# A change to a kernel

A Trainium2 kernel in raw Bass. Each change is traced through the code before it is run; then its result is given, and at the end why.

## The inputs

From the reference program:

~~~python
kernel_name = 'mk_gnn_ffn_d1_gnn_r8_7a94a8'
_drawn_inputs = setup_inputs
def setup_inputs(seed: int=0):
    np.random.seed(seed)
    _w = jnp.asarray
    def _rec_inputs():
        import jax
        import jax.numpy as jnp
        _gk = jax.random.key(seed)
        x = -0.0003713 + 1 * jax.random.normal(jax.random.fold_in(_gk, 1), (6250, 256), jnp.float32)
        src = jax.random.randint(jax.random.fold_in(_gk, 2), (100000,), 0, 6250, jnp.int32)
        dst = jnp.minimum((6250 * jax.random.uniform(jax.random.fold_in(_gk, 3), (100000,)) ** 2.0).astype(jnp.int32), 49999)
        _o = jnp.argsort(dst, stable=True)
        src = src[_o]
        dst = dst[_o]
        return (x, src, dst)
    x, src, dst = _rec_inputs()
    def _L0_gnn_setup():
        import jax, jax.numpy as jnp
        import numpy as np
        N, E, D_IN, D_OUT = (6250, 200000, 256, 256)
        key = jax.random.key(seed)
        k1, k2, k3, k4, k5, k6 = jax.random.split(key, 6)
        x = jax.random.normal(k1, (N, D_IN), dtype=jnp.float32)
        edge_index = jax.random.randint(k2, (2, E), 0, N, dtype=jnp.int64)
        s = 1.0 / np.sqrt(D_IN)
        W1 = jax.random.uniform(k3, (D_OUT, D_IN), minval=-s, maxval=s, dtype=jnp.float32)
        b1 = jax.random.uniform(k4, (D_OUT,), minval=-s, maxval=s, dtype=jnp.float32)
        W2 = jax.random.uniform(k5, (D_OUT, D_IN), minval=-s, maxval=s, dtype=jnp.float32)
        b2 = jax.random.uniform(k6, (D_OUT,), minval=-s, maxval=s, dtype=jnp.float32)
        return {'x': x, 'W1': W1, 'b1': b1, 'W2': W2, 'b2': b2, 'edge_index': edge_index}
    _L0_gnn_all = _L0_gnn_setup()
    _L0_gnn_in = {k: v for k, v in _L0_gnn_all.items() if k in ('W1', 'b1', 'W2', 'b2')}
    del _L0_gnn_all
    def _L0_ffn_setup():
        import jax, jax.numpy as jnp
        import numpy as np
        B, S, D, H, E, K = (8, 1024, 256, 1024, 8, 2)
        key = jax.random.key(seed)
        ks = jax.random.split(key, 7)
        s_in = 1.0 / np.sqrt(D)
        s_hid = 1.0 / np.sqrt(H)
        return {'x': jax.random.normal(ks[0], (B, S, D), dtype=jnp.float32), 'Wg': jax.random.uniform(ks[1], (E, D), jnp.float32, -s_in, s_in), 'bg': jax.random.uniform(ks[2], (E,), jnp.float32, -s_in, s_in), 'W1': jax.random.uniform(ks[3], (E, H, D), jnp.float32, -s_in, s_in), 'b1': jax.random.uniform(ks[4], (E, H), jnp.float32, -s_in, s_in), 'W2': jax.random.uniform(ks[5], (E, D, H), jnp.float32, -s_hid, s_hid), 'b2': jax.random.uniform(ks[6], (E, D), jnp.float32, -s_hid, s_hid)}
    _L0_ffn_all = _L0_ffn_setup()
    _L0_ffn_in = {k: v for k, v in _L0_ffn_all.items() if k in ('Wg', 'bg', 'W1', 'b1', 'W2', 'b2')}
    del _L0_ffn_all
    return {'x': x, 'src': src, 'dst': dst, 'L0_gnn_W1': _L0_gnn_in['W1'], 'L0_gnn_b1': _L0_gnn_in['b1'], 'L0_gnn_W2': _L0_gnn_in['W2'], 'L0_gnn_b2': _L0_gnn_in['b2'], 'L0_ffn_Wg': _L0_ffn_in['Wg'], 'L0_ffn_bg': _L0_ffn_in['bg'], 'L0_ffn_W1': _L0_ffn_in['W1'], 'L0_ffn_b1': _L0_ffn_in['b1'], 'L0_ffn_W2': _L0_ffn_in['W2'], 'L0_ffn_b2': _L0_ffn_in['b2']}
def setup_inputs(seed=0):
    import zlib
    import numpy as np
    out = dict(_drawn_inputs(seed))
    spreads = {}
    factors = {'L0_ffn_b1': 6.405, 'L0_ffn_b2': 5.036}
    for name, (base, spread) in spreads.items():
        noise = np.random.default_rng([zlib.crc32(name.encode()), seed]).standard_normal(out[name].shape)
        drawn = base * np.exp(spread * noise) if base else spread * noise
        out[name] = jnp.asarray(drawn.astype(out[name].dtype))
    for name, factor in factors.items():
        out[name] = (out[name] * factor).astype(out[name].dtype)
    return out
~~~

## The kernel

This version passes the check below. Parts that the changes do not touch are left out, as marked.

~~~python
from contextlib import ExitStack
import concourse.bass as bass
from concourse import mybir
ALU = mybir.AluOpType
ACT = mybir.ActivationFunctionType
AX = mybir.AxisListType
F32 = mybir.dt.float32
F16 = mybir.dt.float16
I32 = mybir.dt.int32
U16 = mybir.dt.uint16
ENG = mybir.EngineType
P = 128
N = 6250
D = 256
DK = D // P
H = 1024
HB = H // P
E = 8
K = 2
EDGES = 100000
NT = -(-N // P)
TAIL = N - (NT - 1) * P
U = 7
NB = NT // U
NP = NT * P
W = D + 1
EPS = 1e-5
EP = 125
EC = EDGES // EP
COLS = [229, 278, 293]
def most_blocks(n, buckets, size):
    return (n + buckets * (size - 1)) // size
R = 16
CH = [-(-most_blocks(EP * c, NT, P) // R) * R for c in COLS]
CH0 = [sum(CH[:g]) for g in range(len(CH))]
NCH = sum(CH)
CMAX, CHMAX = max(COLS), max(CH)
PER = [32, 24, 20]
RB = 13
RT = -(-NT // RB)
LOOPED = [c // p * p for c, p in zip(COLS, PER)]
NPS = 4
T = 256
TT = T // P
TILES = most_blocks(K * N, E, T)
TILES += TILES % 2
SLOTS = TILES * T
SC = SLOTS // P
RING = 4
COLS_E = K * NT
PER_E = 12
class Count:
    def __init__(self):
        self.at = 0
        self.k = 0
    def enter(self, i, per, first=0):
        self.before, self.per = self.at + self.k, per
        self.at, self.k = self.before + (i - first) * per, 0
    def leave(self, trips):
        assert self.k == self.per
        self.at, self.k = self.before + trips * self.per, 0
    def value(self):
        return self.at + self.k
    def up(self):
        self.k += 1
        return self.value()
def gnn_moe(nc, x, src, dst, gw1t, gw2t, gb1, gb2, wgt, bg, w1, b1, w2, b2, out):
    ytab = nc.dram_tensor("ytab", [NP, D], F32, kind="Internal").ap()
    xtab = nc.dram_tensor("xtab", [NP, D], F32, kind="Internal").ap()
    ztab = nc.dram_tensor("ztab", [K * N + SLOTS, D], F32, kind="Internal").ap()
    with ExitStack() as ctx:
        def sb(name, shape, dt=F32):
            return ctx.enter_context(nc.sbuf_tensor(name, shape, dt))
        def sem(name):
            return ctx.enter_context(nc.semaphore(name))
        bank = [ctx.enter_context(nc.psum_tensor(f"bank{i}", [P, 512], F32)) for i in range(8)]
        ident = sb("ident", [P, P])
        ones = sb("ones", [P, P])
        before = sb("before", [P, P])
        iota = sb("iota", [P, P])
# ... lines 81 to 86 left out
        agg = sb("agg", [P, NT * W])
# ... lines 88 to 100 left out
        rowidx = sb("rowidx", [P, NCH], I32)
        minus = sb("minus", [P, NCH])
        offs = sb("offs", [1, NCH], I32)
        stage = sb("stage", [P, R], I32)
        away = sb("away", [P, 2, P])
        onehot = sb("onehot", [P, NPS, P])
        tot = sb("tot", [P, NT])
        nbuck = sb("nbuck", [P, 4])
        nbuck_i = sb("nbuck_i", [P, 2], I32)
        diag = sb("diag", [P, NT])
        base = sb("base", [P, len(COLS), RT * RB])
        ge = sb("ge", [P, CHMAX])
        zeros = sb("zeros", [P, CMAX], F16)
# ... lines 114 to 120 left out
        texp = sb("texp", [1, TILES], I32)
# ... lines 122 to 125 left out
        def take(n, dt=F32):
            a = room[0]
            room[0] += n
            assert room[0] <= 10752
            v = arena[:, a:a + n]
            return v if dt is F32 else v.bitcast(dt)
        rows = take(R * W).rearrange("p (r w) -> p r w", w=W)
        src_i, dst_i = take(EC, I32), take(EC, I32)
        blk16 = take(EC // 2, F16)
        val1, val2 = take(EC), take(EC)
        pos, pos_c, pos_q = take(CMAX), take(CMAX), take(CMAX)
        tmp_i = take(EC, I32)
        inb = take(U * (CMAX + CMAX % 2) // 2, U16).rearrange("p (u c) -> p u c", u=U)
        room[0] = 0
        score = take(NT * E).rearrange("p (t e) -> p t e", e=E)
        sel = [take(NT * E).rearrange("p (t e) -> p t e", e=E) for _ in range(3)]
        cum = take(E * NT).rearrange("p (e t) -> p e t", t=NT)
        prod = take(NT * E).rearrange("p (t e) -> p t e", e=E)
        top = take(K * NT).rearrange("p (k t) -> p k t", k=K)
# ... lines 145 to 157 left out
        xgT = xnT[:, 0:4, :].rearrange("p (b k) n -> p b k n", b=2)
        ysb = yout[:, 0:4, :].rearrange("p (b n) d -> p b n d", b=2)
        z = [w1b.rearrange("p b k h -> p b (k h)")[:, :, 0:U * D].rearrange("p b (u d) -> p b u d", d=D),
             w2b.rearrange("p b k d -> p b (k d)")[:, :, 0:U * D].rearrange("p b (u d) -> p b u d", d=D)]
        G = range(len(COLS))
        s_const, s_tail0, s_x, s_edge, s_w = (sem(n) for n in ("consts", "tail_zeroed", "x_in", "edges_in", "weights_in"))
        s_prep = sem("values_ready")
        s_tot = [sem(f"totals{g}") for g in G] + [sem("totals_e")]
        s_nb = [sem(f"counted{g}") for g in G] + [sem("counted_e")]
        s_nch = [sem(f"rounded{g}") for g in G] + [sem("rounded_e")]
        s_sc = [sem(f"starts{g}") for g in G] + [sem("starts_e")]
        s_dg = [sem(f"spread{g}") for g in G] + [sem("spread_e")]
        s_bs = [sem(f"bases{g}") for g in G] + [sem("bases_e")]
        s_qc = [sem(f"onehots{g}") for g in G] + [sem("onehots_e")]
        s_val = [sem(f"scaled{g}") for g in G] + [sem("scaled_e")]
# ... lines 173 to 177 left out
        s_v = sem("vector_steps")
# ... lines 179 to 181 left out
        s_gate, s_gadd, s_texp = sem("gates_done"), sem("gates_read"), sem("tile_experts")
# ... lines 183 to 196 left out
        def aggregate(eng, trip, begin, ranks=None, placed=lambda g: None):
            for g in G:
                begin(g)
                lo, hi = CH0[g] // R, (CH0[g] + CH[g]) // R
                if g == 0:
                    trip(0, True)
                    lo = 1
                if g + 1 < len(COLS):
                    if ranks:
                        ranks(g + 1, lo, RT)
                    else:
                        with eng.Fori(lo, lo + RT) as i:
                            trip(i, False)
                    lo += RT
                    trip(lo, False, g + 1, 0, True)
                    m = LOOPED[g + 1] // PER[g + 1]
                    with eng.Fori(1, m) as t:
                        trip(lo + t, False, g + 1, t, False)
                    trip(lo + m, False, g + 1, m, False)
                    lo += m + 1
                    placed(g + 1)
                if lo < hi:
                    with eng.Fori(lo, hi) as i:
                        trip(i, False)
        def shared(g, u):
            return g > 0 and u % 2 == 1
        def token_columns(eng, column):
            for u in range(PER_E):
                column(0, u, True)
            with eng.Fori(1, COLS_E // PER_E) as t:
                for u in range(PER_E):
                    column(t, u, False)
            for u in range(COLS_E % PER_E):
                column(COLS_E // PER_E, u, False)
        def columns_of(g, t, r, parts):
            k = min(PER[g], COLS[g] - t * PER[g]) if isinstance(t, int) else PER[g]
            return range(r * k // parts, (r + 1) * k // parts)
        block = ctx.enter_context(nc.Block())
        @block.sync
        def _(sp):
# ... lines 237 to 278 left out
            for b in range(2):
                sp.wait_ge(s_sc2[b], 16 * TT * TILES // 2)
            sp.wait_ge(s_fo, TILES)
            for i in range(NB):
                b = i % 2
# ... lines 284 to 292 left out
            for i in range(NB):
# ... lines 294 to 297 left out
                if full < U:
                    a += full * P
                    sp.dma_start(out[a:N, :], node[0:TAIL, NT - 1, :]).then_inc(s_out, 16)
            sp.wait_ge(s_out, 16 * (NB + 1))
        @block.gpsimd
        def _(pool):
            pool.memset(node[:, NT - 1, :], 0.0).then_inc(s_tail0, 1)
            pool.memset(ones[:, :], 1.0).then_inc(s_const, 1)
            pool.iota(iota[:, :], pattern=[[1, P]], base=0, channel_multiplier=0, allow_small_or_imprecise_dtypes=True).then_inc(s_const, 1)
            pool.iota(iota_q[:, :], pattern=[[1, P]], base=0, channel_multiplier=0, allow_small_or_imprecise_dtypes=True).then_inc(s_const, 1)
            pool.iota(iota_c[:, :], pattern=[[1, CHMAX]], base=0, channel_multiplier=0, allow_small_or_imprecise_dtypes=True).then_inc(s_const, 1)
            pool.iota(part[:, :], pattern=[[1, 1]], base=0, channel_multiplier=1, allow_small_or_imprecise_dtypes=True).then_inc(s_const, 1)
            pool.memset(zero16[:, :], 0.0).then_inc(s_const, 1)
            pool.memset(eps[:, :], EPS).then_inc(s_const, 1)
            pool.wait_ge(s_const, 7)
            pool.affine_select(out=ident[:, :], in_=ones[:, :], compare_op=ALU.is_equal, fill=0.0, base=0,
                               pattern=[[-1, P]], channel_multiplier=1).then_inc(s_const, 1)
            pool.affine_select(out=before[:, :], in_=ones[:, :], compare_op=ALU.is_gt, fill=0.0, base=0,
                               pattern=[[1, P]], channel_multiplier=-1).then_inc(s_const, 1)
            pool.iota(down[:, :], pattern=[[-1, E]], base=E, channel_multiplier=0, allow_small_or_imprecise_dtypes=True).then_inc(s_const, 1)
            pool.memset(agg[:, :], 0.0).then_inc(s_const, 1)
            pool.memset(rows[:, :, D:W], 1.0).then_inc(s_const, 1)
            pool.memset(zeros[:, :], 0.0).then_inc(s_const, 1)
            pool.memset(base[:, :, :], 0.0).then_inc(s_const, 1)
            pool.wait_ge(s_w, 16 * 6)
            pool.tensor_tensor(gb[:, 0], gb[:, 0], gb[:, 1], ALU.add).then_inc(s_const, 1)
            pool.wait_ge(s_const, 15)
            with pool.Fori(0, NB) as i:
                pool.wait_ge(s_xn, i * U + U)
                pool.tensor_tensor(node[:, bass.ds(i * U, U), :], node[:, bass.ds(i * U, U), :],
                                   gb[:, 0:1, :].to_broadcast([P, U, D]), ALU.add).then_inc(s_bias, 1)
            pool.wait_ge(s_yst, 16 * NB)
            def gathers(i, first):
                for h in range(2):
                    if not first:
                        pool.wait_ge(s_agg, (i - 1) * R + (h + 1) * (R // 2))
                    pool.tensor_copy(stage[:, h * (R // 2):(h + 1) * (R // 2)],
                                     rowidx[:, bass.ds(i * R + h * (R // 2), R // 2)]).then_inc(s_stage, 1)
                    pool.wait_ge(s_stage, i * 2 + h + 1)
                    pool.sem_inc(s_pass)
                    for r in range(h * (R // 2), (h + 1) * (R // 2)):
                        pool.indirect_dma_start(out=rows[:, r, 0:D], out_offset=None, in_=ytab[:, :],
                                                in_offset=bass.IndirectOffsetOnAxis(ap=stage[:, r:r + 1], axis=0)).then_inc(s_row[r], 16)
# ... lines 341 to 348 left out
            for u in range(U):
                pool.wait_ge(s_xst[u], 16 * NB)
            pool.wait_ge(s_tr2, NT)
            def fetch(j, b, wait):
                pool.wait_ge(s_gst, j + 1)
                if wait:
                    pool.wait_ge(s_ft, j - 1)
                pool.sem_inc(s_pass)
                for n in range(TT):
                    pool.indirect_dma_start(out=xg[:, b, n, :], out_offset=None, in_=xtab[:, :],
                                            in_offset=bass.IndirectOffsetOnAxis(ap=gstage[:, b, n:n + 1], axis=0)).then_inc(s_g2[b], 16)
            def deliver(j, b):
                pool.wait_ge(s_sst, j + 1)
                pool.wait_ge(s_fo, j + 1)
                pool.sem_inc(s_pass)
                for n in range(TT):
                    pool.indirect_dma_start(out=ztab[:, :], out_offset=bass.IndirectOffsetOnAxis(ap=sstage[:, b, n:n + 1], axis=0),
                                            in_=ysb[:, b, n, :], in_offset=None).then_inc(s_sc2[b], 16)
# ... lines 367 to 375 left out
        def _(act):
            act.wait_ge(s_const, 7)
            def moments(s_pass1, s_pass2, s_done):
                for s_sq in (s_pass1, s_pass2):
                    with act.Fori(0, NB) as i:
                        for u in range(U):
                            t = bass.ds(i * U + u, 1)
                            row = node[:, t, :].rearrange("p a d -> p (a d)")
                            if s_sq is s_pass1:
                                act.activation(xn[:, u, :], row, ACT.Copy, accum_out=total[:, t]).then_inc(s_sq, 1)
                            else:
                                act.activation(xn[:, u, :], row, ACT.Square, bias=less_mean[:, t], accum_out=square[:, t]).then_inc(s_sq, 1)
                        act.wait_ge(s_sq, i * U + U)
                    if s_sq is s_pass1:
                        act.activation(less_mean[:, :], total[:, :], ACT.Copy, scale=-1.0 / D).then_inc(s_pass1, 1)
                        act.wait_ge(s_pass1, NT + 1)
                act.activation(std[:, :], square[:, :], ACT.Sqrt, bias=eps[:, 0:1], scale=1.0 / D).then_inc(s_done, 1)
            act.wait_ge(s_x, 16 * 5)
            moments(s_mv[0], s_mv[1], s_std)
            def scaled(g, c, u, lanes, values, first):
                act.wait_ge(s_qc[g], 2 * c + 1)
                if not (first and u < RING):
                    act.wait_ge(s_pl[g], c - RING + 1)
                k = u % RING
                for which in range(2 if shared(g, u) else 1):
                    ins = act.activation(val[0:lanes, k, which, :], ohq[0:lanes, k, :], ACT.Copy, scale=values[which])
                ins.then_inc(s_val[g], 1)
            def column(g, t, u, first):
                c = t * PER[g] + u
                at = bass.ds(c + sum(COLS[:g]), 1)
                scaled(g, c, u, EP, (val1[0:EP, at], val2[0:EP, at]), first)
            def last_columns(g):
                for c in range(LOOPED[g], COLS[g]):
                    column(g, 0, c, False)
            def linear_out(i, first):
                for u in range(U + 1):
                    if u < U:
                        act.wait_ge(s_tr, i * U + u + 1)
                        act.activation(xnT[:, u, :], bank[u % 2][:, 0:D], ACT.Copy).then_inc(s_xT, 1)
                    if u > 0:
                        act.wait_ge(s_mm, i * U + u)
                        if u == 1 and not first:
                            act.wait_ge(s_yst, i * 16)
                        act.activation(yout[:, u - 1, :], bank[6 + (u - 1) % 2][:, 0:D], ACT.Copy).then_inc(s_y, 1)
                    for k in columns_of(0, i, u, U + 1):
                        column(0, i, k, first)
# ... lines 422 to 425 left out
            def one_hots(i, first, g=None, t=None, first_t=False):
                for r in range(R):
                    c = i * R + r
                    for a in ([0, 1] if r == 0 else [r + 1] if r + 1 < R else []):
                        if not (first and a < 2):
                            act.wait_ge(s_oh, i * R + a - 1)
                        act.activation(away[:, a % 2, :], iota[:, :], ACT.Abs, bias=minus[:, bass.ds(i * R + a, 1)]).then_inc(s_away, 1)
                    act.wait_ge(s_away, c + 1)
                    if not (first and r < NPS):
# ... lines 435 to 453 left out
            def gate_transposes(i):
                for u in range(U):
                    act.wait_ge(s_tr2, i * U + u + 1)
                    act.activation(xnT[:, u, :], bank[u % 2][:, 0:D], ACT.Copy).then_inc(s_xT2, 1)
# ... lines 458 to 465 left out
            def token_column(t, u, first):
                one = bass.ds(t * PER_E + u, 1)
                scaled(g, t * PER_E + u, u, P, (tok_v1[:, one], tok_v2[:, one]), first)
            token_columns(act, token_column)
            act.wait_ge(s_route, 1)
            def gstaging(j, b, wait):
                if wait:
                    act.wait_ge(s_ft, j - 1)
                act.activation(gstage[:, b], gidx[:, bass.ds(j * TT, TT)], ACT.Copy).then_inc(s_gst, 1)
            def relu(j, b, first):
                if first:
                    act.activation(sstage[:, b], sidx[:, j * TT:(j + 1) * TT], ACT.Copy).then_inc(s_sst, 1)
                else:
                    act.wait_ge(s_sc2[b], (i_half[0]) * 16 * TT)
                    act.activation(sstage[:, b], sidx[:, bass.ds(j * TT, TT)], ACT.Copy).then_inc(s_sst, 1)
                act.wait_ge(s_w1[b], (i_half[0] + 1) * 32)
                for m in range(HB):
                    act.wait_ge(s_fh, j * HB + m + 1)
                    if not (first and j == 0) and m == 0:
                        act.wait_ge(s_fy, j)
                    act.activation(hT[:, m, :], bank[1 + m % 4][:, 0:T], ACT.Relu, bias=b1b[:, b, m:m + 1]).then_inc(s_fr, 1)
            i_half = [0]
            for j in range(2):
# ... lines 489 to 496 left out
                    gstaging(i * 2 + b + 2, b, True)
            i_half[0] = TILES // 2 - 1
            for b in range(2):
                relu(TILES - 2 + b, b, False)
        @block.tensor
        def _(pe):
            pe.wait_ge(s_const, 15)
            def transposes(i, u, s_in, s_done, s_free):
                pe.wait_ge(s_in, i * U + u + 1)
                back = 1 if u == 0 else 3 if u == 1 else 2
                if not (isinstance(i, int) and u < 2):
                    pe.wait_ge(s_free, i * U + u - back + 1)
                for k in range(DK):
                    mm = pe.transpose(bank[u % 2][:, k * P:(k + 1) * P], xn[:, u, k * P:(k + 1) * P], ident[:, :])
                mm.then_inc(s_done, 1)
            def bucket_sums(g, lanes, nb):
                pe.wait_ge(s_tot[g], NB if g < len(CH) else 1)
                pe.matmul(bank[6][0:nb, 0:1], tot[0:lanes, 0:nb], ones[0:lanes, 0:1], start=True, stop=True).then_inc(s_nb[g], 1)
                pe.wait_ge(s_nch[g], 1)
                pe.matmul(bank[6][0:nb, 0:1], before[0:nb, 0:nb], nbuck[0:nb, 1:2], start=True, stop=True).then_inc(s_sc[g], 1)
                pe.wait_ge(s_dg[g], 1)
                pe.matmul(bank[6][0:lanes, 0:nb], before[0:lanes, 0:lanes], tot[0:lanes, 0:nb], start=True, stop=False)
                pe.matmul(bank[6][0:lanes, 0:nb], ones[0:nb, 0:lanes], diag[0:nb, 0:nb], start=False, stop=True)
                n = CH[g] if g < len(CH) else TILES
                pe.matmul(bank[7][0:1, 0:n], ones[0:nb, 0:1], ge[0:nb, 0:n], start=True, stop=True).then_inc(s_bs[g], 1)
            def place_ends(g, lanes, n, start):
                for v in range(2):
                    mm = pe.matmul(bank[4 + v][:, 0:n], zero16[0:lanes, :], iota_c[0:lanes, 0:n], start=start, stop=not start)
                if not start:
                    mm.then_inc(s_pl[g], 1)
            def place(g, lanes, c, u, n):
                pe.wait_ge(s_qc[g], 2 * c + 2)
                pe.wait_ge(s_val[g], c + 1)
                for v in range(2):
                    mm = pe.matmul(bank[4 + v][:, 0:n], val[0:lanes, u % RING, v, :], ohc[0:lanes, u % RING, 0:n],
                                   start=False, stop=False, skip_group_check=True)
                mm.then_inc(s_pl[g], 1)
            for g in G:
                bucket_sums(g, EP, NT)
            place_ends(0, EP, CH[0], True)
            def linear(i):
                for u in range(U + 1):
                    if u < U:
                        transposes(i, u, s_xn, s_tr, s_xT)
                    if u > 0:
                        m = u - 1
                        pe.wait_ge(s_xT, i * U + m + 1)
                        back = 1 if m == 0 else 3 if m == 1 else 2
                        if not (isinstance(i, int) and m < 2):
                            pe.wait_ge(s_y, i * U + m - back + 1)
                            pe.wait_ge(s_add, i * U + m - back + 1)
                        for half, b in enumerate((2, 6)):
                            for k in range(DK):
                                mm = pe.matmul(bank[b + m % 2][:, 0:D], xnT[:, m, k * P:(k + 1) * P], gw[:, half, k, :],
                                               start=(k == 0), stop=(k == DK - 1))
                        mm.then_inc(s_mm, 1)
                    for k in columns_of(0, i, u, U + 1):
                        place(0, EP, i * PER[0] + k, k, CH[0])
# ... lines 555 to 560 left out
            def multiply(i, first, g=None, t=None, first_t=False):
# ... lines 562 to 564 left out
                for r in range(R):
# ... lines 566 to 568 left out
                    if not (first and r < NPS):
                        pe.wait_ge(s_sum, n - NPS + 1)
                    pe.matmul(bank[r % NPS][:, 0:W], onehot[:, r % NPS, :], rows[:, r, :], start=True, stop=True).then_inc(s_agg, 1)
                    if g is not None:
                        for u in columns_of(g, t, r, R):
# ... lines 574 to 599 left out
            def turn(j, b, half, first):
                pe.wait_ge(s_g2[b], (half + 1) * 16 * TT)
                if not first:
                    pe.wait_ge(s_fx, j)
                for k in range(DK):
                    for n in range(TT):
                        mm = pe.transpose(bank[0][:, k * T + n * P:k * T + (n + 1) * P], xg[:, b, n, k * P:(k + 1) * P], ident[:, :])
                mm.then_inc(s_ft, 1)
            def hidden(j, b, half):
                pe.wait_ge(s_fx, j + 1)
                pe.wait_ge(s_w1[b], (half + 1) * 32)
                for m in range(HB):
                    if not (isinstance(j, int) and j == 0 and m < 4):
                        pe.wait_ge(s_fr, j * HB + m - 3)
                    for k in range(DK):
                        mm = pe.matmul(bank[1 + m % 4][:, 0:T], w1b[:, b, k, m * P:(m + 1) * P], xgT[:, b, k, :],
                                       start=(k == 0), stop=(k == DK - 1))
                    mm.then_inc(s_fh, 1)
            def output(j, b, half, first):
                pe.wait_ge(s_w2[b], (half + 1) * 32)
                if not first:
                    pe.wait_ge(s_fo, j - 1)
                for n in range(TT):
                    for m in range(HB):
                        if n == 0:
                            pe.wait_ge(s_fr, j * HB + m + 1)
                        mm = pe.matmul(bank[5 + b][:, n * D:(n + 1) * D], hT[:, m, n * P:(n + 1) * P], w2b[:, b, m, :],
                                       start=(m == 0), stop=(m == HB - 1))
                mm.then_inc(s_fy, 1)
# ... lines 629 to 648 left out
        def _(v):
            n = Count()
            def step(ins):
                ins.then_inc(s_v, 1)
                v.wait_ge(s_v, n.up())
            v.wait_ge(s_edge, 32)
            v.wait_ge(s_const, 15)
            s_, d_, t_ = src_i[0:EP, :], dst_i[0:EP, :], tmp_i[0:EP, :]
            step(v.tensor_scalar(t_, s_, 7, None, ALU.logical_shift_right))
            step(v.tensor_copy(blk16[0:EP, :], t_))
            step(v.tensor_scalar(t_, s_, P - 1, None, ALU.bitwise_and))
            step(v.tensor_scalar(s_, d_, 7, 7, ALU.bitwise_and, ALU.logical_shift_left))
            step(v.tensor_tensor(val2[0:EP, :], t_, s_, ALU.add))
            step(v.tensor_scalar(t_, d_, 3, None, ALU.logical_shift_right))
            v.tensor_scalar(val1[0:EP, :], t_, 1.0, None, ALU.add).then_inc(s_prep, 1)
            def bucket_starts(g, lanes, nb, size, shift):
                v.wait_ge(s_nb[g], 1)
                step(v.tensor_scalar(nbuck_i[0:nb, 0:1], bank[6][0:nb, 0:1], float(size - 1), None, ALU.add))
                step(v.tensor_scalar(nbuck_i[0:nb, 1:2], nbuck_i[0:nb, 0:1], shift, None, ALU.logical_shift_right))
                v.tensor_copy(nbuck[0:nb, 1:2], nbuck_i[0:nb, 1:2]).then_inc(s_nch[g], 1)
                v.wait_ge(s_sc[g], 1)
                step(v.tensor_copy(nbuck[0:nb, 2:3], bank[6][0:nb, 0:1]))
                v.tensor_scalar(diag[0:nb, 0:nb], ident[0:nb, 0:nb], nbuck[0:nb, 2:3], float(size), ALU.mult, ALU.mult)
                m = CH[g] if g < len(CH) else TILES
                v.tensor_scalar(ge[0:nb, 0:m], iota_c[0:nb, 0:m], nbuck[0:nb, 2:3], None, ALU.is_ge).then_inc(s_dg[g], 1)
                v.wait_ge(s_bs[g], 1)
                step(v.tensor_scalar(base[0:lanes, g % len(CH), 0:nb], bank[6][0:lanes, 0:nb], -1.0, None, ALU.add))
            def totals(g):
                c0, C = sum(COLS[:g]), COLS[g]
                with v.Fori(0, NB) as i:
                    for u in range(U):
                        ins = v.tensor_scalar(inb[0:EP, u, 0:C], blk16[0:EP, c0:c0 + C], iota[0:EP, bass.ds(i * U + u, 1)], None,
                                              ALU.is_equal, ALU.add, accum_out=tot[0:EP, bass.ds(i * U + u, 1)])
                    ins.then_inc(s_tot[g], 1)
                    v.wait_ge(s_tot[g], i + 1)
                bucket_starts(g, EP, NT, P, 7)
                step(v.tensor_scalar(offs[0:1, CH0[g]:CH0[g] + CH[g]], bank[7][0:1, 0:CH[g]], -1.0, float(W), ALU.add, ALU.mult))
            def ranks(g, i):
                c0, C = sum(COLS[:g]), COLS[g]
                began = n.value()
                done = {}
                def part_of(r):
                    if r < RB:
                        v.wait_ge(s_v, done["copied", r - 3] if r > 2 else began)
                        v.tensor_scalar(inb[0:EP, r % 3, 0:C], blk16[0:EP, c0:c0 + C], iota[0:EP, bass.ds(i * RB + r, 1)], None,
                                        ALU.is_equal).then_inc(s_v, 1)
                        done["compared", r] = n.up()
                    if 2 <= r < RB + 2:
                        u = r - 2
                        v.wait_ge(s_v, done["scanned", u])
                        v.sem_inc(s_pass)
                        v.copy_predicated(pos[0:EP, 0:C], inb[0:EP, u % 3, 0:C], bank[6 + u % 2][0:EP, 0:C]).then_inc(s_v, 1)
                        done["copied", u] = n.up()
                    if 1 <= r < RB + 1:
                        u = r - 1
                        v.wait_ge(s_v, done["copied", u - 2] if u > 1 else done["compared", u])
                        v.tensor_tensor_scan(bank[6 + u % 2][0:EP, 0:C], inb[0:EP, u % 3, 0:C], zeros[0:EP, 0:C],
                                             base[0:EP, g, bass.ds(i * RB + u, 1)], ALU.add, ALU.add).then_inc(s_v, 1)
                        done["scanned", u] = n.up()
                return part_of
            def positions(g):
                C = COLS[g]
                v.wait_ge(s_v, n.value())
                ti = tmp_i[0:EP, 0:C]
                step(v.tensor_copy(got_i[0:EP, 0:C], pos[0:EP, 0:C]))
                step(v.tensor_scalar(ti, got_i[0:EP, 0:C], 7, None, ALU.logical_shift_right))
                step(v.tensor_copy(pos_c[0:EP, 0:C], ti))
                step(v.tensor_scalar(ti, got_i[0:EP, 0:C], P - 1, None, ALU.bitwise_and))
                step(v.tensor_copy(pos_q[0:EP, 0:C], ti))
            got_i = got[:, 5, :]
            def onehots(g, lanes, c, u, m, q, cc, value, first):
                if not (first and u < RING):
                    v.wait_ge(s_pl[g], c - RING + 1)
                    v.wait_ge(s_val[g], c - RING + 1)
                k = u % RING
                v.tensor_scalar(ohq[0:lanes, k, :], iota_q[0:lanes, :], q, None, ALU.is_equal).then_inc(s_qc[g], 1)
                if not shared(g, u):
                    v.tensor_scalar(val[0:lanes, k, 1, :], iota_q[0:lanes, :], q, value, ALU.is_equal, ALU.mult)
                v.tensor_scalar(ohc[0:lanes, k, 0:m], iota_c[0:lanes, 0:m], cc, None, ALU.is_equal).then_inc(s_qc[g], 1)
            def column(g, t, u, first):
                c = t * PER[g] + u
                one, at = bass.ds(c, 1), bass.ds(c + sum(COLS[:g]), 1)
                onehots(g, EP, c, u, CH[g], pos_q[0:EP, one], pos_c[0:EP, one], val2[0:EP, at], first)
            def last_columns(g):
                for c in range(LOOPED[g], COLS[g]):
                    column(g, 0, c, False)
            def edge_tables(g):
                v.wait_ge(s_pl[g], COLS[g] + 1)
                a, m = CH0[g], CH[g]
                w = [got[:, k, 0:m] for k in range(5)]
                step(v.tensor_scalar(w[0], bank[4][:, 0:m], -1.0, None, ALU.add))
                step(v.tensor_copy(w[1], bank[5][:, 0:m]))
                step(v.tensor_scalar(w[2], w[1], 7, None, ALU.logical_shift_right))
                step(v.tensor_scalar(w[3], w[1], P - 1, None, ALU.bitwise_and))
                step(v.scalar_tensor_tensor(out=w[4], in0=w[0], scalar=8.0, in1=w[2], op0=ALU.mult, op1=ALU.add))
                v.tensor_scalar(rowidx[:, a:a + m], w[4], 0.0, None, ALU.max)
                step(v.tensor_scalar(w[1], w[0], 0.0, 1000.0, ALU.is_lt, ALU.mult))
                v.tensor_tensor(minus[:, a:a + m], w[1], w[3], ALU.subtract).then_inc(s_tab, 1)
            def normalise(i, u, s_free, first, s_done):
                if not first:
                    v.wait_ge(s_free, (i - 1) * U + u + 1)
                t = bass.ds(i * U + u, 1)
                v.tensor_scalar(xn[:, u, :], node[:, t, :].rearrange("p a d -> p (a d)"), less_mean[:, t],
                                rstd[:, t], ALU.add, ALU.mult).then_inc(s_done, 1)
            for g in G:
                totals(g)
            with v.Fori(0, RT) as i:
                n.enter(i, 3 * RB)
                part_of = ranks(0, i)
                for r in range(RB + 2):
                    part_of(r)
            n.leave(RT)
            positions(0)
            v.wait_ge(s_std, 1)
            step(v.reciprocal(rstd[:, :], std[:, :]))
            def self_add(i, u):
                v.wait_ge(s_mm, i * U + u + 1)
                v.wait_ge(s_bias, i + 1)
                t = node[:, bass.ds(i * U + u, 1), :].rearrange("p a d -> p (a d)")
                v.tensor_tensor(t, t, bank[2 + u % 2][:, 0:D], ALU.add).then_inc(s_add, 1)
            for u in range(U):
                normalise(0, u, s_tr, True, s_xn)
            def linear_in(i, first, last):
                for u in range(-1, U):
                    for k in columns_of(0, i, u + 1, U + 1):
                        column(0, i, k, first)
                    if u >= 0:
                        self_add(i, u)
                        if not last:
                            normalise(i + 1, u, s_tr, False, s_xn)
# ... lines 779 to 785 left out
            def sums(i, first, g=None, t=None, first_t=False, beside=None):
                _, at = nc.values_load_multi_w_load_instructions(
                    offs[0:1, bass.ds(i * R, R)], engines=[ENG.DVE], min_val=0, max_val=(NT - 1) * W,
                    skip_runtime_bounds_check_because="a count of at most NT - 1 blocks, times W")
                def columns(r):
                    for u in columns_of(g, t, r, R):
                        column(g, t, u, first_t)
                beside = columns if g is not None else beside or (lambda r: None)
                beside(0)
                for r in range(R):
                    c = i * R + r
                    if r + 1 < R:
                        beside(r + 1)
                    v.wait_ge(s_agg, c + 1)
                    if not (first and r == 0):
                        v.wait_ge(s_sum, c)
                    a = agg[:, bass.ds(at[r], W)]
                    v.tensor_tensor(a, a, bank[r % NPS][:, 0:W], ALU.add).then_inc(s_sum, 1)
            def ranks_beside(g, lo, trips):
                with v.Fori(0, trips) as t:
                    n.enter(t, 3 * RB)
                    sums(t + lo, False, beside=ranks(g, t))
                n.leave(trips)
                positions(g)
            aggregate(v, sums, lambda g: None, ranks_beside, edge_tables)
            v.wait_ge(s_sum, NCH)
            step(v.tensor_scalar(rcnt[:, :], agg3[:, :, D], 1.0, None, ALU.max))
            step(v.reciprocal(rcnt[:, :], rcnt[:, :]))
            def h_rows(i):
                for u in range(U):
                    t = bass.ds(i * U + u, 1)
                    h = node[:, t, :].rearrange("p a d -> p (a d)")
                    v.scalar_tensor_tensor(out=h, in0=agg3[:, t, 0:D].rearrange("p a d -> p (a d)"), scalar=rcnt[:, t], in1=h,
                                           op0=ALU.mult, op1=ALU.add, accum_out=total[:, t]).then_inc(s_h, 1)
            def normed(i, first):
                v.wait_ge(s_std2, i + 1)
                v.reciprocal(rstd[:, bass.ds(i * U, U)], std[:, bass.ds(i * U, U)]).then_inc(s_rs2, 1)
                v.wait_ge(s_rs2, i + 1)
                for u in range(U):
                    if not first:
                        v.wait_ge(s_xst[u], i * 16)
                    normalise(i, u, s_tr2, first, s_xn2)
            def scores(i):
                v.wait_ge(s_gate, i * U + U)
                v.tensor_tensor(score[:, bass.ds(i * U, U), :], bank[2][:, 0:U * E].rearrange("p (u e) -> p u e", e=E),
                                gate_b[:, :].rearrange("p (a e) -> p a e", a=1).to_broadcast([P, U, E]), ALU.add).then_inc(s_gadd, 1)
# ... lines 832 to 840 left out
            scores(NB - 1)
            v.wait_ge(s_gadd, NB)
            def all_experts(a):
                return a.rearrange("p (t a) -> p t a", a=1).to_broadcast([P, NT, E])
# ... lines 845 to 853 left out
            v.tensor_tensor(top[:, 1], top[:, 1], top[:, 0], ALU.subtract).then_inc(s_dif, 1)
            step(v.tensor_scalar(vcol[:, 0:1], part[:, :], float(TAIL), None, ALU.is_lt))
            for k in range(K):
                step(v.tensor_scalar(sel[k][:, NT - 1, :], sel[k][:, NT - 1, :], vcol[:, 0:1], None, ALU.mult))
            step(v.tensor_tensor(sel[K], sel[0], sel[1], ALU.add))
            g = len(COLS)
            v.tensor_reduce(tot[:, 0:E], sel[K].rearrange("p t e -> p e t"), AX.X, ALU.add).then_inc(s_tot[g], 1)
            bucket_starts(g, P, E, T, 8)
            v.tensor_scalar(texp[0:1, :], bank[7][0:1, 0:TILES], -1.0, None, ALU.add).then_inc(s_texp, 1)
            for e in range(E):
                ins = v.tensor_tensor_scan(cum[:, e, :], sel[K][:, :, e], zeros[:, 0:NT], base[:, 0, e:e + 1], ALU.add, ALU.add)
            step(ins)
            for k in range(K):
                step(v.tensor_tensor(prod, sel[k], cum.rearrange("p e t -> p t e"), ALU.mult))
                step(v.tensor_reduce(tokpos[:, :, k], prod, AX.X, ALU.add))
# ... lines 869 to 892 left out
            def token_column(t, u, first):
                c = t * PER_E + u
                one = bass.ds(c, 1)
                onehots(g, P, c, u, SC, tok_q[:, one], tok_c[:, one], tok_v2[:, one], first)
# ... lines 897 to 908 left out
            def copy_xT(j, b, first):
                v.wait_ge(s_ft, j + 1)
                if not first:
                    v.wait_ge(s_fh, (j - 1) * HB)
                v.tensor_copy(xgT[:, b].rearrange("p k n -> p (k n)"), bank[0][:, :]).then_inc(s_fx, 1)
            def copy_out(j, b, half, first):
                v.wait_ge(s_fy, j + 1)
                v.wait_ge(s_w2[b], (half + 1) * 32)
                if not first:
                    v.wait_ge(s_sc2[b], half * 16 * TT)
                v.tensor_tensor(ysb[:, b], bank[5 + b][:, :].rearrange("p (n d) -> p n d", d=D),
                                b2b[:, b:b + 1, :].to_broadcast([P, TT, D]), ALU.add).then_inc(s_fo, 1)
# ... lines 921 to 945 left out
def kernel(**inputs):
# ... lines 947 to 962 left out
    args = [nc.dram_tensor(f"in_{k}", v.shape, mybir.dt.from_np(v.dtype), kind="ExternalInput").ap() for k, v in arrays.items()]
    o = nc.dram_tensor("out_0", (N, D), F32, kind="ExternalOutput").ap()
# ... lines 965 to 968 left out
~~~

## The check

Each version is built for the chip and then run in the instruction-level simulator with its race detector on. The run must end, and the outputs must be finite and agree with the reference within bounds. A version can fail by a data race, a semaphore race, a deadlock, NaN or inf, wrong values, a read of memory that it has not written, or a refusal by the build. The simulator fills memory that was never written with NaN and refuses most reads of bytes that still belong to an earlier tile.

## Change 1, to the kernel above

~~~diff
--- before.py
+++ after.py
@@ -104,7 +104,7 @@
         stage = sb("stage", [P, R], I32)
         away = sb("away", [P, 2, P])
         onehot = sb("onehot", [P, NPS, P])
-        tot = sb("tot", [P, NT])
+        tot = sb("tot", [P, len(COLS), NT])
         nbuck = sb("nbuck", [P, 4])
         nbuck_i = sb("nbuck_i", [P, 2], I32)
         diag = sb("diag", [P, NT])
@@ -135,6 +135,8 @@
         val1, val2 = take(EC), take(EC)
         pos, pos_c, pos_q = take(CMAX), take(CMAX), take(CMAX)
         tmp_i = take(EC, I32)
+        n = U * (EC - COLS[0])
+        apart, equal = (agg.bitcast(F16)[:, k * n:(k + 1) * n].rearrange("p (u c) -> p u c", u=U) for k in range(2))
         inb = take(U * (CMAX + CMAX % 2) // 2, U16).rearrange("p (u c) -> p u c", u=U)
         room[0] = 0
         score = take(NT * E).rearrange("p (t e) -> p t e", e=E)
@@ -161,8 +163,10 @@
              w2b.rearrange("p b k d -> p b (k d)")[:, :, 0:U * D].rearrange("p b (u d) -> p b u d", d=D)]
         G = range(len(COLS))
         s_const, s_tail0, s_x, s_edge, s_w = (sem(n) for n in ("consts", "tail_zeroed", "x_in", "edges_in", "weights_in"))
-        s_prep = sem("values_ready")
+        s_blk, s_prep = sem("blocks_ready"), sem("values_ready")
         s_tot = [sem(f"totals{g}") for g in G] + [sem("totals_e")]
+        s_taken = sem("starts_read")
+        s_apart = sem("block_distances")
         s_nb = [sem(f"counted{g}") for g in G] + [sem("counted_e")]
         s_nch = [sem(f"rounded{g}") for g in G] + [sem("rounded_e")]
         s_sc = [sem(f"starts{g}") for g in G] + [sem("starts_e")]
@@ -315,12 +319,13 @@
             pool.affine_select(out=before[:, :], in_=ones[:, :], compare_op=ALU.is_gt, fill=0.0, base=0,
                                pattern=[[1, P]], channel_multiplier=-1).then_inc(s_const, 1)
             pool.iota(down[:, :], pattern=[[-1, E]], base=E, channel_multiplier=0, allow_small_or_imprecise_dtypes=True).then_inc(s_const, 1)
-            pool.memset(agg[:, :], 0.0).then_inc(s_const, 1)
-            pool.memset(rows[:, :, D:W], 1.0).then_inc(s_const, 1)
             pool.memset(zeros[:, :], 0.0).then_inc(s_const, 1)
             pool.memset(base[:, :, :], 0.0).then_inc(s_const, 1)
+            pool.memset(rows[:, :, D:W], 1.0).then_inc(s_const, 1)
             pool.wait_ge(s_w, 16 * 6)
             pool.tensor_tensor(gb[:, 0], gb[:, 0], gb[:, 1], ALU.add).then_inc(s_const, 1)
+            pool.wait_ge(s_tot[-2], NB)
+            pool.memset(agg[:, :], 0.0).then_inc(s_const, 1)
             pool.wait_ge(s_const, 15)
             with pool.Fori(0, NB) as i:
                 pool.wait_ge(s_xn, i * U + U)
@@ -392,6 +397,20 @@
                 act.activation(std[:, :], square[:, :], ACT.Sqrt, bias=eps[:, 0:1], scale=1.0 / D).then_inc(s_done, 1)
             act.wait_ge(s_x, 16 * 5)
             moments(s_mv[0], s_mv[1], s_std)
+            act.wait_ge(s_blk, 1)
+            c0 = COLS[0]
+            with act.Fori(0, NB) as i:
+                for u in range(U):
+                    act.activation(apart[0:EP, u, :], blk16[0:EP, c0:EC], ACT.Abs, bias=iota[0:EP, bass.ds(i * U + u, 1)], scale=-1.0).then_inc(s_apart, 1)
+                act.wait_ge(s_apart, i * U + U)
+                for g in G[1:]:
+                    a = sum(COLS[1:g])
+                    for u in range(U):
+                        ins = act.activation(equal[0:EP, u, a:a + COLS[g]], apart[0:EP, u, a:a + COLS[g]], ACT.Relu, bias=1.0, scale=-1.0,
+                                             accum_out=tot[0:EP, g, bass.ds(i * U + u, 1)])
+                    ins.then_inc(s_tot[g], 1)
+                for g in G[1:]:
+                    act.wait_ge(s_tot[g], i + 1)
             def scaled(g, c, u, lanes, values, first):
                 act.wait_ge(s_qc[g], 2 * c + 1)
                 if not (first and u < RING):
@@ -500,7 +519,7 @@
                 relu(TILES - 2 + b, b, False)
         @block.tensor
         def _(pe):
-            pe.wait_ge(s_const, 15)
+            pe.wait_ge(s_const, 12)
             def transposes(i, u, s_in, s_done, s_free):
                 pe.wait_ge(s_in, i * U + u + 1)
                 back = 1 if u == 0 else 3 if u == 1 else 2
@@ -511,14 +530,16 @@
                 mm.then_inc(s_done, 1)
             def bucket_sums(g, lanes, nb):
                 pe.wait_ge(s_tot[g], NB if g < len(CH) else 1)
-                pe.matmul(bank[6][0:nb, 0:1], tot[0:lanes, 0:nb], ones[0:lanes, 0:1], start=True, stop=True).then_inc(s_nb[g], 1)
+                if g > 0:
+                    pe.wait_ge(s_taken, min(g, len(CH)))
+                pe.matmul(bank[2][0:nb, 0:1], tot[0:lanes, g % len(CH), 0:nb], ones[0:lanes, 0:1], start=True, stop=True).then_inc(s_nb[g], 1)
                 pe.wait_ge(s_nch[g], 1)
-                pe.matmul(bank[6][0:nb, 0:1], before[0:nb, 0:nb], nbuck[0:nb, 1:2], start=True, stop=True).then_inc(s_sc[g], 1)
+                pe.matmul(bank[2][0:nb, 0:1], before[0:nb, 0:nb], nbuck[0:nb, 1:2], start=True, stop=True).then_inc(s_sc[g], 1)
                 pe.wait_ge(s_dg[g], 1)
-                pe.matmul(bank[6][0:lanes, 0:nb], before[0:lanes, 0:lanes], tot[0:lanes, 0:nb], start=True, stop=False)
-                pe.matmul(bank[6][0:lanes, 0:nb], ones[0:nb, 0:lanes], diag[0:nb, 0:nb], start=False, stop=True)
+                pe.matmul(bank[2][0:lanes, 0:nb], before[0:lanes, 0:lanes], tot[0:lanes, g % len(CH), 0:nb], start=True, stop=False)
+                pe.matmul(bank[2][0:lanes, 0:nb], ones[0:nb, 0:lanes], diag[0:nb, 0:nb], start=False, stop=True)
                 n = CH[g] if g < len(CH) else TILES
-                pe.matmul(bank[7][0:1, 0:n], ones[0:nb, 0:1], ge[0:nb, 0:n], start=True, stop=True).then_inc(s_bs[g], 1)
+                pe.matmul(bank[3][0:1, 0:n], ones[0:nb, 0:1], ge[0:nb, 0:n], start=True, stop=True).then_inc(s_bs[g], 1)
             def place_ends(g, lanes, n, start):
                 for v in range(2):
                     mm = pe.matmul(bank[4 + v][:, 0:n], zero16[0:lanes, :], iota_c[0:lanes, 0:n], start=start, stop=not start)
@@ -534,6 +555,7 @@
             for g in G:
                 bucket_sums(g, EP, NT)
             place_ends(0, EP, CH[0], True)
+            pe.wait_ge(s_const, 14)
             def linear(i):
                 for u in range(U + 1):
                     if u < U:
@@ -652,10 +674,11 @@
                 ins.then_inc(s_v, 1)
                 v.wait_ge(s_v, n.up())
             v.wait_ge(s_edge, 32)
-            v.wait_ge(s_const, 15)
+            v.wait_ge(s_const, 12)
             s_, d_, t_ = src_i[0:EP, :], dst_i[0:EP, :], tmp_i[0:EP, :]
             step(v.tensor_scalar(t_, s_, 7, None, ALU.logical_shift_right))
-            step(v.tensor_copy(blk16[0:EP, :], t_))
+            v.tensor_copy(blk16[0:EP, :], t_).then_inc(s_blk, 1)
+            v.wait_ge(s_blk, 1)
             step(v.tensor_scalar(t_, s_, P - 1, None, ALU.bitwise_and))
             step(v.tensor_scalar(s_, d_, 7, 7, ALU.bitwise_and, ALU.logical_shift_left))
             step(v.tensor_tensor(val2[0:EP, :], t_, s_, ALU.add))
@@ -663,26 +686,20 @@
             v.tensor_scalar(val1[0:EP, :], t_, 1.0, None, ALU.add).then_inc(s_prep, 1)
             def bucket_starts(g, lanes, nb, size, shift):
                 v.wait_ge(s_nb[g], 1)
-                step(v.tensor_scalar(nbuck_i[0:nb, 0:1], bank[6][0:nb, 0:1], float(size - 1), None, ALU.add))
+                step(v.tensor_scalar(nbuck_i[0:nb, 0:1], bank[2][0:nb, 0:1], float(size - 1), None, ALU.add))
                 step(v.tensor_scalar(nbuck_i[0:nb, 1:2], nbuck_i[0:nb, 0:1], shift, None, ALU.logical_shift_right))
                 v.tensor_copy(nbuck[0:nb, 1:2], nbuck_i[0:nb, 1:2]).then_inc(s_nch[g], 1)
                 v.wait_ge(s_sc[g], 1)
-                step(v.tensor_copy(nbuck[0:nb, 2:3], bank[6][0:nb, 0:1]))
+                step(v.tensor_copy(nbuck[0:nb, 2:3], bank[2][0:nb, 0:1]))
                 v.tensor_scalar(diag[0:nb, 0:nb], ident[0:nb, 0:nb], nbuck[0:nb, 2:3], float(size), ALU.mult, ALU.mult)
                 m = CH[g] if g < len(CH) else TILES
                 v.tensor_scalar(ge[0:nb, 0:m], iota_c[0:nb, 0:m], nbuck[0:nb, 2:3], None, ALU.is_ge).then_inc(s_dg[g], 1)
                 v.wait_ge(s_bs[g], 1)
-                step(v.tensor_scalar(base[0:lanes, g % len(CH), 0:nb], bank[6][0:lanes, 0:nb], -1.0, None, ALU.add))
-            def totals(g):
-                c0, C = sum(COLS[:g]), COLS[g]
-                with v.Fori(0, NB) as i:
-                    for u in range(U):
-                        ins = v.tensor_scalar(inb[0:EP, u, 0:C], blk16[0:EP, c0:c0 + C], iota[0:EP, bass.ds(i * U + u, 1)], None,
-                                              ALU.is_equal, ALU.add, accum_out=tot[0:EP, bass.ds(i * U + u, 1)])
-                    ins.then_inc(s_tot[g], 1)
-                    v.wait_ge(s_tot[g], i + 1)
+                step(v.tensor_scalar(base[0:lanes, g % len(CH), 0:nb], bank[2][0:lanes, 0:nb], -1.0, None, ALU.add))
+            def group_starts(g):
                 bucket_starts(g, EP, NT, P, 7)
-                step(v.tensor_scalar(offs[0:1, CH0[g]:CH0[g] + CH[g]], bank[7][0:1, 0:CH[g]], -1.0, float(W), ALU.add, ALU.mult))
+                step(v.tensor_scalar(offs[0:1, CH0[g]:CH0[g] + CH[g]], bank[3][0:1, 0:CH[g]], -1.0, float(W), ALU.add, ALU.mult))
+                v.sem_inc(s_taken)
             def ranks(g, i):
                 c0, C = sum(COLS[:g]), COLS[g]
                 began = n.value()
@@ -750,8 +767,13 @@
                 t = bass.ds(i * U + u, 1)
                 v.tensor_scalar(xn[:, u, :], node[:, t, :].rearrange("p a d -> p (a d)"), less_mean[:, t],
                                 rstd[:, t], ALU.add, ALU.mult).then_inc(s_done, 1)
-            for g in G:
-                totals(g)
+            with v.Fori(0, NB) as i:
+                for u in range(U):
+                    ins = v.tensor_scalar(inb[0:EP, u, 0:COLS[0]], blk16[0:EP, 0:COLS[0]], iota[0:EP, bass.ds(i * U + u, 1)], None,
+                                          ALU.is_equal, ALU.add, accum_out=tot[0:EP, 0, bass.ds(i * U + u, 1)])
+                ins.then_inc(s_tot[0], 1)
+                v.wait_ge(s_tot[0], i + 1)
+            group_starts(0)
             with v.Fori(0, RT) as i:
                 n.enter(i, 3 * RB)
                 part_of = ranks(0, i)
@@ -759,6 +781,8 @@
                     part_of(r)
             n.leave(RT)
             positions(0)
+            for g in G[1:]:
+                group_starts(g)
             v.wait_ge(s_std, 1)
             step(v.reciprocal(rstd[:, :], std[:, :]))
             def self_add(i, u):
@@ -807,6 +831,7 @@
                     sums(t + lo, False, beside=ranks(g, t))
                 n.leave(trips)
                 positions(g)
+            v.wait_ge(s_const, 15)
             aggregate(v, sums, lambda g: None, ranks_beside, edge_tables)
             v.wait_ge(s_sum, NCH)
             step(v.tensor_scalar(rcnt[:, :], agg3[:, :, D], 1.0, None, ALU.max))
@@ -857,9 +882,9 @@
                 step(v.tensor_scalar(sel[k][:, NT - 1, :], sel[k][:, NT - 1, :], vcol[:, 0:1], None, ALU.mult))
             step(v.tensor_tensor(sel[K], sel[0], sel[1], ALU.add))
             g = len(COLS)
-            v.tensor_reduce(tot[:, 0:E], sel[K].rearrange("p t e -> p e t"), AX.X, ALU.add).then_inc(s_tot[g], 1)
+            v.tensor_reduce(tot[:, 0, 0:E], sel[K].rearrange("p t e -> p e t"), AX.X, ALU.add).then_inc(s_tot[g], 1)
             bucket_starts(g, P, E, T, 8)
-            v.tensor_scalar(texp[0:1, :], bank[7][0:1, 0:TILES], -1.0, None, ALU.add).then_inc(s_texp, 1)
+            v.tensor_scalar(texp[0:1, :], bank[3][0:1, 0:TILES], -1.0, None, ALU.add).then_inc(s_texp, 1)
             for e in range(E):
                 ins = v.tensor_tensor_scan(cum[:, e, :], sel[K][:, :, e], zeros[:, 0:NT], base[:, 0, e:e + 1], ALU.add, ALU.add)
             step(ins)
~~~

### Trace

1. The diff in order.
 - `tot` becomes `[P, 3, NT]`.
 - `apart` and `equal` are F16 views of `agg`.
 - `s_blk`, `s_taken` and `s_apart` are new semaphores.
 - Pool reorders its constants and clears `agg` last, after `s_tot[-2]`.
 - ScalarE counts groups 1 and 2 with Abs and Relu, `accum_out` into `tot`.
 - TensorE first waits for `s_const` 12, later 14; `bucket_sums` moves from banks 6/7 to 2/3 and waits on `s_taken`.
 - VectorE first waits for 12, signals `s_blk`, reads banks 2/3, counts only group 0, runs `group_starts(1)` and `(2)` after `ranks(0)`, and waits for 15 before `aggregate`.
 - The expert total uses `tot[:, 0, 0:E]`, and `texp` reads bank 3.

2. Extent of the views. NT = 49 and W = 257, so `agg` has 12593 fp32, or 25186 halves, per partition. n = 7·(800−229) = 3997, and two views need 7994. `equal` starts at byte 7994, a multiple of two; the Trainium skill asks only for element alignment. Group 1 uses columns 0..277 of a view and group 2 uses 278..570, the last of 571. The source `blk16[0:EP, 229:800]` has the same 571 columns in the same order. `tot` grows by 98·4 = 392 bytes, too small for a space sum. The variable `n` is consumed while the tuple is unpacked; later printed uses of `n` are generator variables, local to engine functions or parameters.

3. Constant counts. First seven, then `ident` 8, `before` 9, `down` 10, `zeros` 11, `base` 12, `rows` 13, `gb` 14, `agg` 15. All increments come from Pool. VectorE at 12 has `iota`, `ident`, `iota_c`, `zeros` and `base`, everything its starts and `ranks(0)` read. Its first printed access to `agg` is in `sums`, behind 15. TensorE at 12 has `before`, `ones`, `ident`, `zero16` and `iota_c`. At 14 it has `rows[:, :, D:W]`, and 14 also lies behind Pool's `s_w` wait, so `gw` has landed before `linear`. No reader is left early.

4. Does clearing `agg` late close a cycle? `s_tot` has four entries, so `s_tot[-2]` is group 2, and the wait is for 7. ScalarE raises it after `moments` (needing `s_x` and constants 7) and `s_blk`. VectorE raises `s_blk` after `s_edge` and constant 12, both earlier than Pool's block. Pool then clears and reaches 15. Pool's bias loop waits on `s_xn`, whose first seven increments VectorE produces without needing 15 first; VectorE's own wait for 15 comes only before `aggregate`. There is no cycle.

5. ScalarE loop against itself. Trip 0: seven Abs writes raise `s_apart` to 7, and `wait_ge(s_apart, i * U + U)` asks 7. Then seven Relus per group follow, `s_tot[1]` = `s_tot[2]` = 1, both awaited before trip 1 rewrites `apart`. Trip 3: 28 and 4. Trip 6: 49 and 7. `tot` columns run 0..48. The Pool clear after `s_tot[2]` = 7 follows every Relu: the group 2 increment is on the last ScalarE instruction of the trip, and the Trainium skill calls ScalarE's queue strict FIFO, but issue order alone is not completion. Could the last group 1 Relus be unfinished? They precede seven further Relus on one in-order pipeline whose last one signals on completion. The old `totals` relied on one increment after seven instructions likewise; on ScalarE the stream is pipelined and FIFO, so the last completion covers the earlier ones.

6. Values. Abs gives |j − block|, an integer of at most 49, exact in F16. Relu(1 − that) is 1 on equality and otherwise 0. The accumulator adds fp32 results along the free dimension per the Trainium skill on activation tables, so a count up to 293 is exact, the same as the `is_equal` sum. `iota` as bias is a per-partition pointer of value j. The immediate bias 1.0 is a form the skill allows (immediate scale and bias); how the builder materialises it is not printed. The output is F16 in SBUF while `accum_out` is fp32.

7. `s_blk`. `v.tensor_copy(blk16[0:EP, :], t_).then_inc(s_blk, 1)` is followed by VectorE's own `wait_ge(s_blk, 1)` before `t_` is rewritten. ScalarE waits for the same 1. The dropped `step` lowers `n` by one, and `Count` tracks that itself. No printed write touches `blk16` while the two engines read it.

8. Bank 2 across groups. Group 0: `s_nb[0]`, VectorE reads, `s_nch[0]`, TensorE overwrites, `s_sc[0]`, VectorE copies under `step`, then `s_dg[0]`, and the base and `ge` matmuls signal `s_bs[0]`. VectorE then reads banks 2 and 3 under `step`, and `v.sem_inc(s_taken)` runs after that completion wait. TensorE's group 1 may start as soon as `s_tot[1]` is 7, even during `ranks(0)`, but waits for `s_taken` ≥ 1; group 2 waits for 2. The new wait thus replaces the order that VectorE's own `totals` formerly gave. Meanwhile `ranks(0)` scans into banks 6 and 7, disjoint from 2 and 3; on the old banks this would have collided.

9. `nbuck`, `diag` and `ge` are single buffers. VectorE writes group 1's only after `s_bs[0]`, which is on the last TensorE matmul; matmuls complete in program order per the Trainium skill. `base[:, 1]` and `offs` for group 1 do not touch what `ranks(0)` reads.

10. Could `linear` write bank 2 or 3 while VectorE still reads group 2's starts? TensorE passes `place_ends` (banks 4, 5) and the 14 wait, then `transposes(0, 0, ...)` waits `s_xn` ≥ 1. `normalise(0, ...)` comes after `group_starts(2)`, whose reads are stepped, and after `s_std`. The same wait protects banks 6/7 from the end of `ranks(0)`, since `positions(0)` begins with a wait on `n.value()`. Closed.

11. Expert pass, g = 3. `tot[:, 0, 0:E]` was last read by TensorE before `s_bs[0]`. `s_tot[3]` needs 1; `s_taken` needs min(3, 3) = 3, and there are three increments. Bank 2 was last used for gate scores, whose VectorE reads end with `v.wait_ge(s_gadd, NB)` before `s_tot[3]`. Bank 3's sums were read before `s_sum` reached NCH. FFN `hidden` writes banks 1..4 only after `s_fx`, later on VectorE than the `texp` read. The gate matmul lines are left out; their last result is consumed by `scores(NB - 1)` first.

12. Start flags in banks 2/3: each single matmul has `start=True`; the base pair is start, then accumulate, with no other bank 2 matmul between. The `ge` matmul goes to bank 3, so its bank-wide bit clear leaves bank 2 alone.

13. Progress: VectorE at `group_starts(1)` waits `s_nb[1]`, which needs ScalarE's counts and `s_taken` 1, already given. TensorE's group 2 needs `s_taken` 2, raised at the end of group 1. ScalarE's `column` work starts after its loop and needs nothing earlier.

14. Forecast. No printed fault was found. The riskiest new accesses are the ScalarE scratch inside `agg`, closed by Pool's `wait_ge(s_tot[-2], NB)` and VectorE's `wait_ge(s_const, 15)`, and the reuse of bank 2, closed by `s_taken` and `s_xn`. What remains is builder acceptance of the tensor-level `agg.bitcast(F16)` and the immediate Relu bias, which the printed lines do not settle. A pass is expected.

Verdict before the run: it passes the check (chance of passing: 86 in 100).

### Result

The version passed the check.

## Why change 1 passed

A near version failed with a data race:

~~~text
PsumBankConflict: PSUM bank conflict (core 0): PE WRITE(bank2) and the earlier DVE READ(bank2) both use PSUM bank 2, partitions 0-31, and nothing orders them: the earlier instruction is DVE instruction #63 and engine PE is only synchronized with DVE instructions through #62.
Prior Instruction I-8301 : DVE TensorScalarPtr wait:S[bases0]>=1 out=[dt.float32@base_set:[[156, 125], [1, 49]]] in=[dt.float32@bank2_set:[[512, 125], [1, 49]], -1] op0=AluOpType.add reverse0=False op1=AluOpType.bypass reverse1=False apply_transpose=False is_tensor_scalar_addr=False is_scalar_tensor_tensor=False is_tensor_tensor_scan=False negate_second_output=False  update:S[vector_steps]++1
[cut]
~~~

From that version to this one:

~~~diff
--- before.py
+++ after.py
@@ -166,4 +166,5 @@
         s_blk, s_prep = sem("blocks_ready"), sem("values_ready")
         s_tot = [sem(f"totals{g}") for g in G] + [sem("totals_e")]
+        s_taken = sem("starts_read")
         s_apart = sem("block_distances")
         s_nb = [sem(f"counted{g}") for g in G] + [sem("counted_e")]
@@ -530,4 +531,6 @@
             def bucket_sums(g, lanes, nb):
                 pe.wait_ge(s_tot[g], NB if g < len(CH) else 1)
+                if g > 0:
+                    pe.wait_ge(s_taken, min(g, len(CH)))
                 pe.matmul(bank[2][0:nb, 0:1], tot[0:lanes, g % len(CH), 0:nb], ones[0:lanes, 0:1], start=True, stop=True).then_inc(s_nb[g], 1)
                 pe.wait_ge(s_nch[g], 1)
@@ -697,4 +700,5 @@
                 bucket_starts(g, EP, NT, P, 7)
                 step(v.tensor_scalar(offs[0:1, CH0[g]:CH0[g] + CH[g]], bank[3][0:1, 0:CH[g]], -1.0, float(W), ALU.add, ALU.mult))
+                v.sem_inc(s_taken)
             def ranks(g, i):
                 c0, C = sum(COLS[:g]), COLS[g]
~~~

The weakest place is the start of `bucket_sums(1)`. In the original kernel VectorE raised `s_tot[1]` after its group 0 reads, because `totals(1)` followed `bucket_starts(0, ...)`, so TensorE's wait on it also covered those reads. Now ScalarE raises `s_tot[1]`; through `s_blk` that covers VectorE only up to its `blk16` copy and says nothing about its later reads of `bank[2]`. The count matmul into `bank[2]` is kept behind VectorE's reads by `pe.wait_ge(s_taken, min(g, len(CH)))`. The matching `v.sem_inc(s_taken)` comes after two reads that `step` has awaited: the `base` read of bank 2 and the `offs` read of bank 3.

The near version lacks the semaphore, the wait and the increment. Its message names DVE #63, waiting on `bases0`, reading `bank2` as [125, 49] and adding -1: group 0's write of `base`. TensorE was synchronized only through #62, likely the `ge` instruction that raises `s_dg[0]`. The PE write is not identified; likely it is group 1's count matmul.

The deciding rule is on the Trainium skill's PSUM page and in the message: two engines using one bank and quadrant must be ordered. A different address in the bank does not help. The near version on a chip: not run; the page reports an error and wrong data when such accesses overlap.

The trace in hindsight. The forecast was right. Step 8 decided it: TensorE "may start as soon as `s_tot[1]` is 7, even during `ranks(0)`, but waits for `s_taken` ≥ 1". It also saw that this replaces the order VectorE's own `totals` gave, which is what the near version's run shows. Recounted: constants 12, 14 and 15; views of 3997 halves each; three `s_taken` increments against a last wait of 3. Step 11 rested partly on left-out gate lines and said so. The result settles in the build and simulator the doubts of steps 6 and 14 about `agg.bitcast(F16)` and the immediate Relu bias.

To carry over. When a producer's work moves to another engine, list what its semaphore also implied about the old engine's reads of a reused PSUM bank, and check that a new wait covers the last of those reads.
